# GCN aggregation: the one-hot window product is reoriented to 64-row windows, with an SBUF copy and a PE transpose before the add, a two-ahead one-hot, and new stage and linear-layer schedules

A Trainium2 kernel in raw Bass, reviewed for correctness before it was run.

## The reference

~~~python
import numpy as np
import jax
import jax.numpy as jnp
def _softmax(x, axis=-1):
    return jax.nn.softmax(x, axis=axis)
def _gelu(x):
    return jax.nn.gelu(x, approximate=True)
def _silu(x):
    return jax.nn.silu(x)
def _sigmoid(x):
    return jax.nn.sigmoid(x)
def _layernorm(x, axis=-1, eps=1e-05):
    m = jnp.mean(x, axis=axis, keepdims=True)
    v = jnp.var(x, axis=axis, keepdims=True)
    return (x - m) / jnp.sqrt(v + eps)
def _scatter_add(tgt, idx, src, axis=0):
    return tgt.at[idx].add(src)
def _segment_sum(src, seg, n):
    return jax.ops.segment_sum(src, seg, n)
kernel_name = 'mk_gnn_ffn_d1_gnn_r8_cf3b71'
def setup_inputs(seed: int=0):
    np.random.seed(seed)
    _w = jnp.asarray
    def _rec_inputs():
        import jax
        import jax.numpy as jnp
        _gk = jax.random.key(seed)
        x = -0.0002117 + 1 * jax.random.normal(jax.random.fold_in(_gk, 1), (12500, 256), jnp.float32)
        _s = jax.random.randint(jax.random.fold_in(_gk, 2), (100000,), 0, 12500, jnp.int32)
        _d = jax.random.randint(jax.random.fold_in(_gk, 3), (100000,), 0, 12500, jnp.int32)
        _loop = jnp.arange(12500, dtype=jnp.int32)
        src = jnp.concatenate([_s, _d, _loop])
        dst = jnp.concatenate([_d, _s, _loop])
        _o = jnp.argsort(dst, stable=True)
        src = src[_o]
        dst = dst[_o]
        return (x, src, dst)
    x, src, dst = _rec_inputs()
    def _L0_gnn_setup():
        import jax, jax.numpy as jnp
        import numpy as np
        N_NODES = 12500
        N_EDGES = 200000
        IN_CH = 256
        OUT_CH = 256
        BN_EPS = 1e-05
        def gcn_conv(x, W, b, src, dst, n_nodes):
            loop = jnp.arange(n_nodes)
            s = jnp.concatenate([src, loop])
            d = jnp.concatenate([dst, loop])
            ones = jnp.ones(s.shape[0], dtype=x.dtype)
            deg = jax.ops.segment_sum(ones, d, num_segments=n_nodes)
            dinv = jnp.where(deg > 0, jax.lax.rsqrt(deg), 0.0)
            norm = dinv[s] * dinv[d]
            xw = x @ W
            msg = xw[s] * norm[:, None]
            out = jax.ops.segment_sum(msg, d, num_segments=n_nodes)
            return out + b
        def batch_norm(x, gamma, beta):
            mean = jnp.mean(x, axis=0)
            var = jnp.mean(jnp.square(x - mean), axis=0)
            return (x - mean) * jax.lax.rsqrt(var + BN_EPS) * gamma + beta
        key = jax.random.key(seed)
        ks = jax.random.split(key, 8)
        x = jax.random.normal(ks[0], (N_NODES, IN_CH), dtype=jnp.float32)
        edge_index = jax.random.randint(ks[1], (2, N_EDGES), 0, N_NODES, dtype=jnp.int32)
        s1 = 1.0 / np.sqrt(IN_CH)
        s2 = 1.0 / np.sqrt(OUT_CH)
        W1 = jax.random.uniform(ks[2], (IN_CH, OUT_CH), jnp.float32, -s1, s1)
        b1 = jnp.zeros((OUT_CH,), jnp.float32)
        W2 = jax.random.uniform(ks[3], (OUT_CH, OUT_CH), jnp.float32, -s2, s2)
        b2 = jnp.zeros((OUT_CH,), jnp.float32)
        gamma1 = jnp.ones((OUT_CH,), jnp.float32)
        beta1 = jnp.zeros((OUT_CH,), jnp.float32)
        gamma2 = jnp.ones((OUT_CH,), jnp.float32)
        beta2 = jnp.zeros((OUT_CH,), jnp.float32)
        return {'x': x, 'edge_index': edge_index, 'W1': W1, 'b1': b1, 'W2': W2, 'b2': b2, 'gamma1': gamma1, 'beta1': beta1, 'gamma2': gamma2, 'beta2': beta2}
    _L0_gnn_all = _L0_gnn_setup()
    _L0_gnn_in = {k: v for k, v in _L0_gnn_all.items() if k in ('W1', 'b1', 'W2', 'b2', 'gamma1', 'beta1', 'gamma2', 'beta2')}
    del _L0_gnn_all
    def _L0_ffn_setup():
        import jax, jax.numpy as jnp
        import numpy as np
        E, D, H, TOP_K = (6, 256, 256, 2)
        ROUTER_H = D // 2
        key = jax.random.key(seed)
        ks = jax.random.split(key, 12)
        s = 1.0 / np.sqrt(D)
        sh = 1.0 / np.sqrt(H)
        sr = 1.0 / np.sqrt(ROUTER_H)
        return {'features': jax.random.normal(ks[0], (8, 512, D), dtype=jnp.float32), 'router_w1': jax.random.uniform(ks[1], (D, ROUTER_H), jnp.float32, -s, s), 'router_b1': jnp.zeros((ROUTER_H,), jnp.float32), 'router_w2': jax.random.uniform(ks[2], (ROUTER_H, E), jnp.float32, -sr, sr), 'router_b2': jnp.zeros((E,), jnp.float32), 'expert_w1': jax.random.uniform(ks[3], (E, D, H), jnp.float32, -s, s), 'expert_b1': jnp.zeros((E, H), jnp.float32), 'expert_w2': jax.random.uniform(ks[4], (E, H, H), jnp.float32, -sh, sh), 'expert_b2': jnp.zeros((E, H), jnp.float32), 'expert_w3': jax.random.uniform(ks[5], (E, H, D), jnp.float32, -sh, sh), 'expert_b3': jnp.zeros((E, D), jnp.float32)}
    _L0_ffn_all = _L0_ffn_setup()
    _L0_ffn_in = {k: v for k, v in _L0_ffn_all.items() if k in ('router_w1', 'router_b1', 'router_w2', 'router_b2', 'expert_w1', 'expert_b1', 'expert_w2', 'expert_b2', 'expert_w3', 'expert_b3')}
    del _L0_ffn_all
    return {'x': x, 'src': src, 'dst': dst, 'L0_gnn_W1': _L0_gnn_in['W1'], 'L0_gnn_b1': _L0_gnn_in['b1'], 'L0_gnn_W2': _L0_gnn_in['W2'], 'L0_gnn_b2': _L0_gnn_in['b2'], 'L0_gnn_gamma1': _L0_gnn_in['gamma1'], 'L0_gnn_beta1': _L0_gnn_in['beta1'], 'L0_gnn_gamma2': _L0_gnn_in['gamma2'], 'L0_gnn_beta2': _L0_gnn_in['beta2'], 'L0_ffn_router_w1': _L0_ffn_in['router_w1'], 'L0_ffn_router_b1': _L0_ffn_in['router_b1'], 'L0_ffn_router_w2': _L0_ffn_in['router_w2'], 'L0_ffn_router_b2': _L0_ffn_in['router_b2'], 'L0_ffn_expert_w1': _L0_ffn_in['expert_w1'], 'L0_ffn_expert_b1': _L0_ffn_in['expert_b1'], 'L0_ffn_expert_w2': _L0_ffn_in['expert_w2'], 'L0_ffn_expert_b2': _L0_ffn_in['expert_b2'], 'L0_ffn_expert_w3': _L0_ffn_in['expert_w3'], 'L0_ffn_expert_b3': _L0_ffn_in['expert_b3']}
def reference(x, src, dst, L0_gnn_W1, L0_gnn_b1, L0_gnn_W2, L0_gnn_b2, L0_gnn_gamma1, L0_gnn_beta1, L0_gnn_gamma2, L0_gnn_beta2, L0_ffn_router_w1, L0_ffn_router_b1, L0_ffn_router_w2, L0_ffn_router_b2, L0_ffn_expert_w1, L0_ffn_expert_b1, L0_ffn_expert_w2, L0_ffn_expert_b2, L0_ffn_expert_w3, L0_ffn_expert_b3):
    import jax
    import jax.numpy as jnp
    def _L0_gnn_ref(x, edge_index, W1, b1, W2, b2, gamma1, beta1, gamma2, beta2):
        import jax, jax.numpy as jnp
        import numpy as np
        N_NODES = 12500
        N_EDGES = 200000
        IN_CH = 256
        OUT_CH = 256
        BN_EPS = 1e-05
        def gcn_conv(x, W, b, src, dst, n_nodes):
            loop = jnp.arange(n_nodes)
            s = jnp.concatenate([src, loop])
            d = jnp.concatenate([dst, loop])
            ones = jnp.ones(s.shape[0], dtype=x.dtype)
            deg = jax.ops.segment_sum(ones, d, num_segments=n_nodes)
            dinv = jnp.where(deg > 0, jax.lax.rsqrt(deg), 0.0)
            norm = dinv[s] * dinv[d]
            xw = x @ W
            msg = xw[s] * norm[:, None]
            out = jax.ops.segment_sum(msg, d, num_segments=n_nodes)
            return out + b
        def batch_norm(x, gamma, beta):
            mean = jnp.mean(x, axis=0)
            var = jnp.mean(jnp.square(x - mean), axis=0)
            return (x - mean) * jax.lax.rsqrt(var + BN_EPS) * gamma + beta
        src, dst = (edge_index[0], edge_index[1])
        identity = x
        out = gcn_conv(x, W1, b1, src, dst, N_NODES)
        out = jax.nn.relu(batch_norm(out, gamma1, beta1))
        out = gcn_conv(out, W2, b2, src, dst, N_NODES)
        out = batch_norm(out, gamma2, beta2)
        out = jax.nn.relu(out + identity)
        return out
    def _L0_ffn_ref(features, router_w1, router_b1, router_w2, router_b2, expert_w1, expert_b1, expert_w2, expert_b2, expert_w3, expert_b3):
        import jax, jax.numpy as jnp
        import numpy as np
        E, D, H, TOP_K = (6, 256, 256, 2)
        ROUTER_H = D // 2
        rh = jax.nn.relu(features @ router_w1 + router_b1)
        expert_logits = jax.nn.softmax(rh @ router_w2 + router_b2, axis=-1)
        top_w, top_i = jax.lax.top_k(expert_logits, TOP_K)
        routing_weights = jax.nn.softmax(top_w, axis=-1)
        h1 = jax.nn.relu(jnp.einsum('bsd,edh->bseh', features, expert_w1) + expert_b1)
        h2 = jax.nn.relu(jnp.einsum('bseh,ehf->bsef', h1, expert_w2) + expert_b2)
        expert_out = jnp.einsum('bsef,efo->bseo', h2, expert_w3) + expert_b3
        sel = jnp.take_along_axis(expert_out, top_i[:, :, :, None], axis=2)
        combined = jnp.sum(sel * routing_weights[..., None], axis=2)
        return combined
    edge_index = jnp.stack([src, dst])
    x = x + _L0_gnn_ref(_layernorm(x, axis=-1), edge_index, L0_gnn_W1, L0_gnn_b1, L0_gnn_W2, L0_gnn_b2, L0_gnn_gamma1, L0_gnn_beta1, L0_gnn_gamma2, L0_gnn_beta2)
    x = x + _L0_ffn_ref(_layernorm(x, axis=-1)[None], L0_ffn_router_w1, L0_ffn_router_b1, L0_ffn_router_w2, L0_ffn_router_b2, L0_ffn_expert_w1, L0_ffn_expert_b1, L0_ffn_expert_w2, L0_ffn_expert_b2, L0_ffn_expert_w3, L0_ffn_expert_b3)[0]
    return x
_drawn_inputs = setup_inputs
def setup_inputs(seed=0):
    import zlib
    import numpy as np
    out = dict(_drawn_inputs(seed))
    spreads = {'L0_gnn_b1': (0.0, 0.8),
     'L0_gnn_b2': (0.0, 0.8),
     'L0_gnn_gamma1': (1.0, 0.2),
     'L0_gnn_beta1': (0.0, 0.1),
     'L0_gnn_gamma2': (1.0, 0.2),
     'L0_gnn_beta2': (0.0, 0.1),
     'L0_ffn_router_b1': (0.0, 0.363),
     'L0_ffn_router_b2': (0.0, 0.1),
     'L0_ffn_expert_b1': (0.0, 0.8),
     'L0_ffn_expert_b2': (0.0, 0.497),
     'L0_ffn_expert_b3': (0.0, 0.1)}
    factors = {}
    for name, (base, spread) in spreads.items():
        noise = np.random.default_rng([zlib.crc32(name.encode()), seed]).standard_normal(out[name].shape)
        drawn = base * np.exp(spread * noise) if base else spread * noise
        out[name] = jnp.asarray(drawn.astype(out[name].dtype))
    for name, factor in factors.items():
        out[name] = (out[name] * factor).astype(out[name].dtype)
    return out
~~~

## The kernel before

This version passed the check below.

Parts that the change does not touch are left out, as marked.

~~~python
from contextlib import ExitStack
import numpy as np
import concourse.bass as bass
from concourse import mybir
F32 = mybir.dt.float32
BF16 = mybir.dt.bfloat16
I32 = mybir.dt.int32
U32 = mybir.dt.uint32
ALU = mybir.AluOpType
ACT = mybir.ActivationFunctionType
AX = mybir.AxisListType
RMAX = bass.bass_isa.ReduceOp.max
RADD = bass.bass_isa.ReduceOp.add
P = 128
RB = 112
BPC = 4
CH = RB * BPC
EC = P
CPG = 4
GE = EC * CPG
WIN = 64
GWIN = 256
DCH = 16
TB = 2
TOK = P * TB
SLOTS = 8
BIG = float(1 << 20)
EPS = 1e-5
# ... lines 29 to 50 left out
def gnn_moe(nc, N, E, x, src, dst, W1, b1, W2, b2, gamma1, beta1, gamma2, beta2,
            rw1, rb1, rw2, rb2, ew1, eb1, ew2, eb2, ew3, eb3, out):
    D = x.shape[1]
    KH = D // P
    NX = ew1.shape[0]
    NCH, NG, NT, STRIDE = sizes(N, E)
    STRIDES = NG // STRIDE
    NPAD = NCH * CH
    NBLK = NCH * BPC
    NW = -(-NPAD // GWIN)
    WIDTH = max(NPAD, NW * GWIN)
    WMAX = NPAD - WIN
    TG = min(NT * P, NG + 32)
    TAIL = N - (NCH - 1) * CH
    PAIRS = NCH // 2
    PARTS = 3
    LOW = P // 2
    NHI = NPAD // LOW
    DSTEPS = NG * CPG // DCH
    DBASE = 4 if DSTEPS % 4 == 0 else 2
    HWIN = 12
    NBASE = DSTEPS // DBASE
    BASE_GROUPS = NG // NBASE
    LATE = 2 * min(4, NCH // 6, WIDTH // (2 * BPC * (D + 9)))
    EARLY = NCH - LATE
    ROW = D + 8
    XR = NPAD + TOK
    DUOS = [(a, b) for a in range(NX) for b in range(a + 1, NX)]
    NDUO = len(DUOS)
    TILES = (NPAD + NDUO * (TOK - 1)) // TOK
    TILES += TILES % 2
    LEVELS = -(-NPAD // TOK)
    assert D == 256 and 3 <= STRIDES <= NCH + 1 and PAIRS >= 4 and NPAD % P == 0 and NHI <= GWIN and LATE < EARLY // 2 and NHI >= 2 * HWIN and NHI % 2 == 0 and NHI // 2 <= P and 2 * (NHI + HWIN) <= 512 and DSTEPS >= 4 and NBLK <= P and NT <= 4 and 0 < TAIL <= CH and rw1.shape[1] == P and TILES <= GWIN and NX <= 8 and KH * TOK <= 512 and TB * D <= 512
    t_dram = [nc.dram_tensor(f"messages_{n}", (NPAD, PARTS * D), BF16, kind="Internal").ap() for n in (1, 2)]
    routed = nc.dram_tensor("routed_rows", (NDUO * XR + TOK, ROW), F32, kind="Internal").ap()
    w_dram = nc.dram_tensor("window_starts", (NT * P,), I32, kind="Internal").ap()
    dinv_dram = nc.dram_tensor("dinv_row", (NPAD,), F32, kind="Internal").ap()
    with ExitStack() as ctx:
        def sb(name, shape, dt=F32):
            return ctx.enter_context(nc.sbuf_tensor(name, shape, dt))
        def sem(name):
            return ctx.enter_context(nc.semaphore(name))
        def sems(name, n):
            return [sem(f"{name}{i}") for i in range(n)]
        acc = sb("acc", [P, KH, WIDTH])
        dinvT = sb("dinvT", [P, WIDTH])
        tables = sb("tables", [P, 2 * max(TG * CPG, KH * 2 * CH)])
        relT = tables[:, 0:TG * CPG]
        srcT = tables[:, TG * CPG:2 * TG * CPG]
        ring = sb("ring", [P, SLOTS * PARTS * D // 2])
        onehot_mem = sb("onehot_mem", [P, 2 * CPG * GWIN // 2])
        rows_mem = sb("rows_mem", [P, 4 * BPC * D])
        xbuf = rows_mem[:, 0:2 * BPC * D].rearrange("p (u b f) -> p u b f", u=2, b=BPC)
        rbuf = rows_mem[:, 2 * BPC * D:4 * BPC * D].rearrange("p (u b f) -> p u b f", u=2, b=BPC)
        wconv = sb("wconv", [P, 2, KH, D])
        vec = sb("vec", [P, 6, KH])
        ident = sb("ident", [P, P])
        iota_bf = sb("iota_bf", [P, GWIN], BF16)
        idx_stage = sb("idx_stage", [P, 2, SLOTS], I32)
        relk = sb("relk", [P, CPG])
        wrow = sb("wrow", [1, NT * P], I32)
        bnst = sb("bnst", [P, KH, NCH, 6])
        ln_part = sb("ln_part", [RB, 3, BPC])
        ln_mean = sb("ln_mean", [RB, NBLK])
        ln_rstd = sb("ln_rstd", [RB, NBLK])
        ln_tmp = sb("ln_tmp", [RB, 3, NBLK])
        dcol = sb("dcol", [RB, NBLK])
        dn = sb("dn", [NBLK, RB])
        wlo = sb("wlo", [P, NT])
        whi = sb("whi", [P, NT])
        w_int = sb("w_int", [P, NT], I32)
        flags = sb("flags", [P, 4])
        bad_int = sb("bad_int", [P, 1], I32)
        bn_mv = sb("bn_mv", [P, KH, 2])
        bn_sc = sb("bn_sc", [P, 4, KH])
        marker = sb("marker", [P, 2, 5])
        ps = ctx.enter_context(nc.psum_tensor("ps", [P, 8, 512], F32))
        accflat = acc[:, :, :].rearrange("p k n -> p (k n)")
        TE = NT * GE
        dst_i = accflat[:, 0:TE].bitcast(I32).rearrange("p (t e) -> p t e", t=NT)
        src_i = accflat[:, TE:2 * TE].bitcast(I32).rearrange("p (t e) -> p t e", t=NT)
        dst_f = accflat[:, 2 * TE:3 * TE].rearrange("p (t e) -> p t e", t=NT)
        src_f = accflat[:, 3 * TE:4 * TE].rearrange("p (t e) -> p t e", t=NT)
        tmp_f = accflat[:, 4 * TE:5 * TE].rearrange("p (t e) -> p t e", t=NT)
        iota_i = accflat[:, 5 * TE:5 * TE + GWIN].bitcast(I32)
        lent = [5 * TE + GWIN]
        def lend(n_bytes):
            a = accflat[:, lent[0]:lent[0] + n_bytes // 4]
# ... lines 139 to 162 left out
        PART = BPC * PARTS * D // 2
# ... lines 164 to 167 left out
        LATE_BLOCKS = LATE * BPC
# ... lines 169 to 188 left out
        EA, EB = 2 * KH * D + 2 * KH + 1, KH * D + D
# ... lines 190 to 213 left out
        XBUFS = len(xrow)
# ... lines 215 to 221 left out
        WX_CHUNKS = min(NCH, -(-NX * (EA + EB) // CH))
# ... lines 223 to 237 left out
        RANKS = 128
# ... lines 239 to 250 left out
        base_ready, deg_total, deg_checked, deg_flag, deg_kept, dg_turned = [
            sem(n) for n in ("base_ready", "deg_total", "deg_checked", "deg_flag", "deg_kept", "dg_turned")]
        dn_turned, root_wanted, root_done = sem("dn_turned"), sem("root_wanted"), sem("root_done")
        stat_x_in, stats_done = sems("stat_x_in", 2), sem("stats_done")
        late_in = sem("late_in")
        row_chain = sem("row_chain")
        dve_chain = sem("dve_chain")
        got = sems("got", SLOTS)
        stage_ready, chunks_used = sem("stage_ready"), sem("chunks_used")
        oh_fast, ev_fast = sems("oh_fast", 2), sems("ev_fast", 2)
        oh_gen, mm_gen, ev_gen, rk_gen = sems("oh_gen", 2), sems("mm_gen", 2), sems("ev_gen", 2), sems("rk_gen", 2)
        agg_done = sem("agg_done")
        x_in_sem = sems("x_in", 4)
        v_ready, v_turned, v_kept = sem("v_ready"), sem("v_turned"), sem("v_kept")
        hi_done, r1_done, mid_done, lo_done = sems("hi_done", 2), sems("r1_done", 2), sems("mid_done", 2), sems("lo_done", 2)
        stored = sems("stored", 4)
        lin_done, lin_scaled, lin_biased = sems("lin_done", 2), sems("lin_scaled", 2), sems("lin_biased", 2)
        bn_var, bn_sd, bn_ready = sem("bn_var"), sem("bn_sd"), sem("bn_ready")
        relu_done, y_ready, y_kept, y_turned = sem("relu_done"), sem("y_ready"), sem("y_kept"), sem("y_turned")
# ... lines 270 to 272 left out
        sh_done, ex_done, gap_done, e2_done = sem("sh_done"), sem("ex_done"), sem("gap_done"), sem("e2_done")
        xf_done, z_added = sems("xf_done", 2), sem("z_added")
        st_done, var_chain, xf_chain, route_chain = sem("st_done"), sem("var_chain"), sem("xf_chain"), sem("route_chain")
        pos_done = sem("pos_done")
        mb_ready, ranked, run_ready, rows_ready = sem("mb_ready"), sem("ranked"), sem("run_ready"), sem("rows_ready")
        routed_out = sems("routed_out", XBUFS)
        ln_bias_ready = sem("ln_bias_ready")
        masks_made, ones_made, counted, fill_ready, filled = sem("masks_made"), sem("ones_made"), sem("counted"), sem("fill_ready"), sem("filled")
        tiles_known, rows_in = sem("tiles_known"), sems("rows_in", 2)
        xh_ready, tile_turned, xT_done, expert_a, expert_b = sem("xh_ready"), sem("tile_turned"), sem("xT_done"), sem("expert_a"), sem("expert_b")
        l1_done, l2_done, l3_done = sem("l1_done"), sem("l2_done"), sem("l3_done")
        h1_act, h1_dve, h2_act, h2_dve = sem("h1_act"), sem("h1_dve"), sem("h2_act"), sem("h2_dve")
        y_biased, y_weighted, ids_ready, added = sem("y_biased"), sem("y_weighted"), sem("ids_ready"), sems("added", 2)
        NCONST = 2 + 6
        NROUTER, NEXPERT = 4, 4 * NX + 2 * KH
        GATHERS = NG * CPG
        L1, L2 = 0, 1
        def nodes(ap, t):
            return ap[bass.ds(t * CH, CH), :].rearrange("(b p) f -> p b f", p=RB)
        def in_pairs(eng, body, last=PAIRS):
            for u in range(2):
                body(u, u)
            if last > 1:
                with eng.Fori(1, last) as i:
                    for u in range(2):
                        body(i * 2 + u, u)
        def turned_rows(q):
            return ps[0:RB, 2 * q:2 * q + 2, :].rearrange("p a (b f) -> p (a b) f", b=2)
        def in_fours(eng, body, first=0, last=NCH):
            for t in range(first, 4):
                body(t, t % 4)
            if NCH > 8:
                with eng.Fori(1, NCH // 4 - 1) as i:
                    for q in range(4):
                        body(i * 4 + q, q)
            for t in range(max(NCH - 4, 4), last):
                body(t, t % 4)
        def strides(eng, fours, end, middle=None):
            per = STRIDE // 4
            def stride(g):
                at = 0
                if isinstance(g, int) and g == 0:
                    fours(0)
                    at = 1
                for upto, then in ((per // 2, middle), (per, end)):
                    if upto > at:
                        hold(eng)
                        with eng.Fori(at, upto) as i:
                            fours(g * per + i)
                        at = upto
# ... lines 323 to 355 left out
        def _(sp):
# ... lines 357 to 407 left out
            DINV_STEP = 2 * STRIDE * CPG // NCH
            def dinv_load(t):
                wait(sp, chunks_used, t * DINV_STEP)
                sp.dma_start(dinvT[:, bass.ds(t * CH, CH)], dinv_row[:, bass.ds(t * CH, CH)].to_broadcast([P, CH])).then_inc(dinv_in, 16)
            dinv_load(0)
# ... lines 413 to 417 left out
            in_fours(sp, y_store)
            sp.wait_ge(lin_scaled[1], NCH)
            with nc.allow_non_contiguous_dma(reason="small vectors, one feature a partition"):
                sp.dma_start(rw1_sb, rw1.rearrange("(k p) n -> p k n", p=P)).then_inc(router_in, 16)
# ... lines 422 to 453 left out
            def tile_load(s, u):
                wait(sp, y_biased, 3 * s - 5 if not isinstance(s, int) or s >= 2 else 0)
                hold(sp)
                at = sp.value_load(tile_at_int[0:1, bass.ds(s, 1)], min_val=0, max_val=NDUO * XR)
# ... lines 458 to 464 left out
        def _(pool):
            pool.memset(ident[:, :], 0.0).then_inc(ident_ready, 1)
            pool.iota(iota_i, pattern=[[1, GWIN]], base=0, channel_multiplier=0).then_inc(iota_ready, 1)
            pool.iota(group_i, pattern=[[P, NT]], base=0, channel_multiplier=1).then_inc(group_ready, 1)
            pool.wait_ge(ident_ready, 1)
# ... lines 470 to 473 left out
            pool.partition_all_reduce(flags[:, 1:2], flags[:, 0:1], P, RMAX).then_inc(span_all, 1)
            pool.wait_ge(deg_total, 1)
            pool.partition_all_reduce(deg_check[:, 1:2], deg_check[:, 0:1], P, RADD).then_inc(deg_checked, 1)
            def gathers(layer):
                done = layer * GATHERS
                for q in range(4):
                    pool.wait_ge(stored[q], 16 * (NCH // 4) * (layer + 1))
                def gather(i, u, first):
                    c0 = i * (2 * SLOTS) + u * SLOTS
                    pool.wait_ge(stage_ready, i * 2 + u + 1 + done // SLOTS)
                    for s in range(SLOTS):
                        wait(pool, chunks_used, c0 + s - SLOTS + 1 + done)
                        hold(pool)
                        pool.indirect_dma_start(
                            out=slots[:, s, :], out_offset=None, in_=t_dram[layer],
                            in_offset=bass.IndirectOffsetOnAxis(ap=idx_stage[:, u, s:s + 1], axis=0),
                        ).then_inc(got[s], 16)
                for u in range(2):
                    gather(0, u, True)
                if GATHERS > 2 * SLOTS:
                    with pool.Fori(1, GATHERS // (2 * SLOTS)) as i:
                        for u in range(2):
                            gather(i, u, False)
# ... lines 497 to 529 left out
            def put_rows(s, u):
                pool.wait_ge(y_weighted, s + 1)
                wait(pool, added[1 - u], 16 * TB * (half(s - 1, 1 - u) + 1) if not isinstance(s, int) or s > 0 else 0)
                hold(pool)
                for b in range(TB):
# ... lines 535 to 541 left out
        def _(act):
# ... lines 543 to 550 left out
            def row_stats(t, u):
# ... lines 552 to 566 left out
                hold(act)
                act.activation(ln_tmp[:, 0, bass.ds(t * BPC, BPC)], ln_part[:, 2, :], ACT.Copy, scale=1.0 / D).then_inc(stats_done, 1)
            in_pairs(act, row_stats, EARLY // 2)
            act.wait_ge(root_wanted, 1)
# ... lines 571 to 573 left out
            def v_high(t, q):
                act.wait_ge(v_ready, t + 1)
                wait(act, stored[q], 16 * (t // 4))
                hold(act)
                act.activation(v_parts[q][:, :, 0:D], v_row[q], ACT.Copy).then_inc(hi_done[0], 1)
            def v_middle(t, q):
                act.wait_ge(r1_done[0], t + 1)
                hold(act)
                act.activation(v_parts[q][:, :, D:2 * D], v_left[q], ACT.Copy).then_inc(mid_done[0], 1)
            def v_keep(t, q):
                act.wait_ge(v_turned, t + 1)
                hold(act)
                act.activation(acc[:, :, bass.ds(t * CH, CH)], ps[:, 2 * q:2 * q + KH, 0:CH], ACT.Copy).then_inc(v_kept, 1)
            def v_step(t, q):
                ends = isinstance(t, int)
                if not ends or t > 0:
                    v_middle(t - 1, (q - 1) % 4)
                if not ends or t + 1 < NCH:
                    v_high(t + 1, (q + 1) % 4)
                v_keep(t, q)
# ... lines 594 to 596 left out
            def aggregate(layer):
                done = layer * GATHERS
                def stage(i, u):
                    wait(act, chunks_used, (i - 1) * (2 * SLOTS) + u * SLOTS + SLOTS + done)
                    hold(act)
                    act.activation(idx_stage[:, u, :], srcidx[:, bass.ds(i * (2 * SLOTS) + u * SLOTS, SLOTS)],
                                   ACT.Copy).then_inc(stage_ready, 1)
                def stages(i):
                    for u in range(2):
                        stage(i, u)
                def add_bias(t):
                    act.wait_ge(lin_scaled[layer], t + 1)
                    hold(act)
                    for k in range(KH):
                        last = act.activation(acc[:, k, bass.ds(t * CH, CH)], lin_tmp[:, k, :], ACT.Identity,
                                              bias=vec[:, 3 * layer, k:k + 1])
                    last.then_inc(lin_biased[layer], 1)
                def stride_end(g):
                    if not isinstance(g, int) or g >= 3:
                        add_bias(g - 3)
                with act.If(bad == 0):
                    strides(act, stages, stride_end)
                    for t in range(max(STRIDES - 3, 0), NCH):
                        add_bias(t)
                with act.Else():
                    stages(0)
                    with act.Fori(1, NG // 4) as i:
                        stages(i)
                    with act.Fori(0, NCH) as t:
                        add_bias(t)
                act.wait_ge(bn_var, layer + 1)
                act.activation(bn_sc[:, 0, :], bn_sc[:, 1, :], ACT.Sqrt).then_inc(bn_sd, 1)
            act.wait_ge(src_kept, 1)
            act.wait_ge(consts_in, 16 * NCONST)
            act.wait_ge(flag_ready, 1)
            bad = act.value_load(bad_int[0:1, 0:1], min_val=0, max_val=1)
# ... lines 633 to 639 left out
            def y_step(t, q):
                ends = isinstance(t, int)
                if not ends or t > 0:
                    act.wait_ge(r1_done[1], t)
                    hold(act)
                    act.activation(y_parts[(q - 1) % 4][:, :, D:2 * D], turned_rows((q - 1) % 4), ACT.Copy).then_inc(mid_done[1], 1)
                act.wait_ge(y_turned, t + 1)
                wait(act, stored[q], 16 * (NCH // 4 + t // 4))
                hold(act)
                act.activation(y_parts[q][:, :, 0:D], turned_rows(q), ACT.Copy).then_inc(hi_done[1], 1)
                if not ends or t + 2 < NCH:
                    relu(t + 2)
            relu(0)
            relu(1)
            in_fours(act, y_step)
            act.wait_ge(r1_done[1], NCH)
            act.activation(y_parts[3][:, :, D:2 * D], turned_rows(3), ACT.Copy).then_inc(mid_done[1], 1)
            aggregate(L2)
            act.wait_ge(bn_ready, 2)
# ... lines 659 to 685 left out
            def keep_xfT(t):
                wait(act, rh_done, t)
                act.wait_ge(x_turned, t + 1)
                hold(act)
                act.activation(xfT, ps[:, 4:4 + KH, 0:CH], ACT.Copy).then_inc(xfT_done, 1)
            def router_hidden(t):
                wait(act, lg_mm, t)
# ... lines 693 to 731 left out
            def take_hidden(s, u, x, e):
# ... lines 733 to 737 left out
                hold(act)
                act.activation(we[u][x][:, 0:EA].unsqueeze(1), wx[:, bass.ds(e, 1), 0:EA], ACT.Copy).then_inc(expert_a, 1)
            def take_last(s, u, x, e):
                if not isinstance(s, int) or s > 1:
                    act.wait_ge(l3_done, 2 * s + x - 3)
                    act.wait_ge(y_biased, 3 * s - 4)
                hold(act)
                act.activation(we[u][x][:, EA:EA + EB].unsqueeze(1), wx[:, bass.ds(e, 1), EA:EA + EB], ACT.Copy).then_inc(expert_b, 1)
            def keep_xT(s):
                wait(act, l1_done, 4 * s)
                act.wait_ge(tile_turned, s + 1)
                hold(act)
                act.activation(xT, ps[:, 0, :].rearrange("p (k n) -> p k n", k=KH), ACT.Copy).then_inc(xT_done, 1)
            def hidden(layer, s, u, x):
                done, used, hT, out_sem = ((l1_done, (l2_done, 4 * s + 2 * x - 2), h1T, h1_act),
                                           (l2_done, (l3_done, 2 * s + x - 1), h2T, h2_act))[layer]
                if not isinstance(s, int) or s > 0:
                    wait(act, *used)
                act.wait_ge(done, 4 * s + 2 * x + 1)
                hold(act)
                bias = we[u][x][:, 2 * KH * D + layer * KH:2 * KH * D + layer * KH + 1]
# ... lines 759 to 783 left out
        def _(dve):
# ... lines 785 to 841 left out
            def deg_step(d, u, high, oh, before):
# ... lines 843 to 848 left out
                dve.tensor_tensor(oh, iota_rep[:, 0:width, :],
                                  high[:, here].unsqueeze(1).to_broadcast([P, width, DCH]), ALU.is_equal).then_inc(deg_onehot, 1)
            def fast_steps(b):
                for u in range(DBASE):
# ... lines 853 to 895 left out
            step(dve.reciprocal(ln_rstd[:, :], ln_rstd[:, :]))
            dve.wait_ge(flag_ready, 1)
            dve.wait_ge(w_row, 48)
            bad = dve.value_load(bad_int[0:1, 0:1], min_val=0, max_val=1)
            def aggregate(run):
                def sums(at, width):
                    return acc[:, :, bass.ds(at, width)]
                def partial(u, width):
                    return ps[:, 2 * u:2 * u + KH, 0:width]
                def product_done(n):
                    wait(dve, chunks_used, n * CPG + run * GATHERS if not isinstance(n, int) or n > 0 else 0)
                def make_onehot(g, u):
                    for j in range(CPG):
                        last = dve.tensor_scalar(onehot[:, u, j, 0:WIN], iota_bf[:, 0:WIN],
                                                 relT[:, bass.ds(g * CPG + j, 1)], None, ALU.is_equal)
                    last.then_inc(oh_fast[run], 1)
                def fast(g, u):
                    product_done(g)
                    hold(dve)
                    make_onehot(g + 1, 1 - u)
                    w = dve.value_load(wrow[0:1, bass.ds(g, 1)], min_val=0, max_val=WMAX)
                    product_done(g + 1)
                    wait(dve, ev_fast[run], g)
                    dve.tensor_tensor(sums(w, WIN), sums(w, WIN), partial(u, WIN), ALU.add).then_inc(ev_fast[run], 1)
                def general(g):
                    dve.wait_ge(rk_gen[run], g * (NW + 1) + 1)
                    hold(dve)
                    dve.tensor_copy(relk[:, :], relT[:, bass.ds(g * CPG, CPG)]).then_inc(rk_gen[run], 1)
                    with dve.Fori(0, NW) as k:
                        s = g * NW + k
                        dve.wait_ge(rk_gen[run], g * (NW + 1) + k + 2)
                        dve.wait_ge(mm_gen[run], s + 1)
                        hold(dve)
                        for j in range(CPG):
                            last = dve.tensor_scalar(onehot[:, 0, j, :], iota_bf[:, :], relk[:, j:j + 1], None, ALU.is_equal)
                        last.then_inc(oh_gen[run], 1)
                        dve.wait_ge(oh_gen[run], s + 1)
                        dve.tensor_scalar(relk[:, :], relk[:, :], float(GWIN), None, ALU.subtract).then_inc(rk_gen[run], 1)
                        dve.wait_ge(mm_gen[run], s + 2)
                        dve.wait_ge(ev_gen[run], s + 1)
                        hold(dve)
                        dve.tensor_tensor(sums(k * GWIN, GWIN), sums(k * GWIN, GWIN), partial(0, GWIN),
                                          ALU.add).then_inc(ev_gen[run], 1)
                    dve.memset(marker[:, run, 2:3], 0.0).then_inc(chunks_used, CPG)
                def scale(t, bank=4):
                    dve.wait_ge(dinv_in, 16 * NCH)
# ... lines 942 to 944 left out
                    part = dinvT[:, bass.ds(t * CH, CH)].unsqueeze(1).to_broadcast([P, KH, CH])
                    dve.tensor_tensor(lin_tmp, ps[:, bank:bank + KH, 0:CH], part, ALU.mult).then_inc(lin_scaled[run], 1)
                def stats(t, width=CH):
                    dve.wait_ge(lin_biased[run], t + 1)
                    hold(dve)
                    for k in range(KH):
                        last = dve.bn_stats(bnst[:, k, bass.ds(t, 1), :].rearrange("p o s -> p (o s)"),
                                            acc[:, k, bass.ds(t * CH, width)])
                    return last
                def fours(i):
                    for q in range(4):
                        fast(i * 4 + q, q % 2)
                def stride_end(g):
                    if not isinstance(g, int) or g >= 2:
                        scale(g - 2)
                    if not isinstance(g, int) or g >= 3:
                        stats(g - 3)
                with dve.If(bad == 0):
                    make_onehot(0, 0)
                    strides(dve, fours, stride_end)
                    dve.wait_ge(ev_fast[run], NG)
                    dve.memset(marker[:, run, 3:4], 0.0).then_inc(agg_done, 1)
                    for t in range(max(STRIDES - 2, 0), NCH):
                        if t > 0:
                            stats(t - 1)
                        scale(t, last_banks(t))
                with dve.Else():
                    dve.memset(marker[:, run, 0:1], 0.0).then_inc(mm_gen[run], 1)
                    dve.memset(marker[:, run, 1:2], 0.0).then_inc(ev_gen[run], 1)
                    dve.memset(marker[:, run, 4:5], 0.0).then_inc(rk_gen[run], 1)
                    with dve.Fori(0, NG) as g:
                        general(g)
                    dve.wait_ge(ev_gen[run], NG * NW + 1)
                    dve.memset(marker[:, run, 3:4], 0.0).then_inc(agg_done, 1)
                    scale(0)
                    with dve.Fori(1, NCH) as t:
                        stats(t - 1)
                        scale(t)
# ... lines 983 to 1059 left out
            VAR_STEPS, ROUTE_STEPS, PLACE_STEPS = 6, 21, 2
# ... lines 1061 to 1202 left out
            dve.tensor_copy(tile_at_int, tile_at).then_inc(tiles_known, 1)
            def hidden(layer, s, u, x):
                done, used, hT, out_sem = ((l1_done, (l2_done, 4 * s + 2 * x - 2), h1T, h1_dve),
                                           (l2_done, (l3_done, 2 * s + x - 1), h2T, h2_dve))[layer]
                if not isinstance(s, int) or s > 0:
                    wait(dve, *used)
                dve.wait_ge(done, 4 * s + 2 * x + 2)
                hold(dve)
                bias = we[u][x][:, 2 * KH * D + layer * KH + 1:2 * KH * D + layer * KH + 2]
# ... lines 1212 to 1220 left out
            def keep_ids(s, u):
# ... lines 1222 to 1232 left out
                dve.tensor_tensor(wsel[:, u, :, :], wterm[:, :, 0, :], wterm[:, :, 1, :], ALU.add).then_inc(ids_ready, 1)
            def weigh(s, u, x, terms, into, done):
                for b in range(TB):
                    last = dve.scalar_tensor_tensor(out=yrow[u][:, b, :], in0=terms[b], scalar=wsel[:, u, x, b:b + 1], in1=into[b],
                                                    op0=ALU.mult, op1=ALU.add)
                last.then_inc(done, 1)
            def biases(s, u):
                rows = [yrow[u][:, b, :] for b in range(TB)]
# ... lines 1241 to 1271 left out
        def _(pe):
            def turn(out, in_, last_sem=None):
                n = in_.shape[0]
                return pe.transpose(out, in_, ident[0:n, 0:n])
# ... lines 1276 to 1309 left out
            def deg_product(d, u, first=False, final=False):
                pe.wait_ge(deg_onehot, DSTEPS + d + 1)
                hold(pe)
                for j in range(DCH // 2):
                    last = pair_product(u, j, oh_hi[u], slice(0, NHI), first and j == 0, final and j == DCH // 2 - 1)
                last.then_inc(deg_summed, 1)
            with pe.If(uncounted == 1):
                for u in range(2):
                    deg_product(u, u, first=u == 0, final=False)
                if DSTEPS > 4:
                    with pe.Fori(1, DSTEPS // 2 - 1) as i:
                        for u in range(2):
                            deg_product(i * 2 + u, u)
# ... lines 1323 to 1327 left out
                    last = pe.matmul(ps[0:NHI // 2, NT + 1, c * LOW:(c + 1) * LOW],
                                     counted_in[:, j, :].rearrange("p (h c) -> p c h", c=2)[:, c, :],
                                     ident[:, :].rearrange("p (l j) -> p j l", j=2)[:, j, :], start=j == 0, stop=j == 1)
            last.then_inc(dg_turned, 1)
            pe.wait_ge(flag_ready, 1)
            pe.wait_ge(tables_ready, 1)
            bad = pe.value_load(bad_int[0:1, 0:1], min_val=0, max_val=1)
            def aggregate(run):
                done = run * GATHERS
                def product(u, ohu, j, s, width):
                    for k in range(KH):
                        for n in range(PARTS):
                            last = pe.matmul(ps[:, 2 * u + k, 0:width], slots[:, s, n * D + k * P:n * D + (k + 1) * P],
                                             onehot[:, ohu, j, 0:width], start=j == 0 and n == 0,
                                             stop=j == CPG - 1 and n == PARTS - 1)
                    return last
                def landed(s, use):
                    pe.wait_ge(got[s], 16 * (use + done // SLOTS + 1))
                def fast(i, q):
                    g, u = i * 4 + q, q % 2
                    pe.wait_ge(oh_fast[run], g + 1)
                    wait(pe, ev_fast[run], g - 1)
                    for j in range(CPG):
                        s = (q * CPG + j) % SLOTS
                        landed(s, i * 2 + (q * CPG + j) // SLOTS)
                        product(u, u, j, s, WIN).then_inc(chunks_used, 1)
                def general(i, u):
                    g = i * 2 + u
                    for j in range(CPG):
                        landed(u * CPG + j, i)
                    hold(pe)
                    with pe.Fori(0, NW) as k:
                        s = g * NW + k
                        pe.wait_ge(oh_gen[run], s + 1)
                        pe.wait_ge(ev_gen[run], s + 1)
                        for j in range(CPG):
                            last = product(0, 0, j, u * CPG + j, GWIN)
                        last.then_inc(mm_gen[run], 1)
                def lin_part(t, m, bank=4):
                    for k in range(KH):
                        last = pe.matmul(ps[:, bank + m, 0:CH], wconv[:, run, k, m * P:(m + 1) * P],
                                         acc[:, k, bass.ds(t * CH, CH)], start=k == 0, stop=k == KH - 1)
                    return last
                def lin_begin(t):
                    wait(pe, lin_scaled[run], t)
                    for m in range(KH - 1):
                        lin_part(t, m)
                def lin_finish(t):
                    lin_part(t, KH - 1).then_inc(lin_done[run], 1)
                def lin(t):
                    lin_begin(t)
                    lin_finish(t)
                def fours(i):
                    for q in range(4):
                        fast(i, q)
                def stride_end(g):
                    if not isinstance(g, int) or g >= 1:
                        pe.wait_ge(ev_fast[run], (g + 1) * STRIDE)
                        lin_begin(g - 1)
                def stride_middle(g):
                    if not isinstance(g, int) or g >= 2:
                        lin_finish(g - 2)
                with pe.If(bad == 0):
                    strides(pe, fours, stride_end, stride_middle)
                    lin_finish(STRIDES - 2)
                    for t in range(STRIDES - 1, NCH):
                        wait(pe, lin_scaled[run], t - 1)
                        for m in range(KH):
                            last = lin_part(t, m, last_banks(t))
                        last.then_inc(lin_done[run], 1)
                with pe.Else():
                    with pe.Fori(0, NG // 2) as i:
                        for u in range(2):
                            general(i, u)
                    pe.wait_ge(agg_done, run + 1)
                    lin(0)
                    with pe.Fori(1, NCH) as t:
                        lin(t)
            pe.wait_ge(dn_in, 32)
            turn(ps[0:RB, 7, 0:NBLK], dn[:, :]).then_inc(dn_turned, 1)
            def v_turn(t, q):
                pe.wait_ge(v_ready, t + 1)
                wait(pe, v_kept, t - 3)
                for b in range(BPC):
                    for k in range(KH):
                        last = turn(ps[:, 2 * q + k, b * RB:(b + 1) * RB], v_row[q][:, b, k * P:(k + 1) * P])
                last.then_inc(v_turned, 1)
            in_fours(pe, v_turn)
# ... lines 1416 to 1418 left out
            def y_turn(t, q):
                pe.wait_ge(y_ready, t + 1)
                wait(pe, lo_done[1], t - 3)
                for b in range(BPC):
                    for k in range(KH):
                        at = (b % 2) * D + k * P
                        last = turn(ps[0:RB, 2 * q + b // 2, at:at + P], ybuf[q % 2][:, k, b * RB:(b + 1) * RB])
                last.then_inc(y_turned, 1)
            in_fours(pe, y_turn)
# ... lines 1428 to 1500 left out
            def turn_tile(s, u):
# ... lines 1502 to 1507 left out
                last.then_inc(tile_turned, 1)
            def hidden(layer, s, u, x):
                if layer == 0:
                    pe.wait_ge(xT_done, s + 1)
                    pe.wait_ge(expert_a, 2 * s + x + 1)
                    for f in (h2_act, h2_dve):
                        wait(pe, f, 2 * s + x - 1 if not isinstance(s, int) or s > 0 else 0)
                    rhs, done = xT, l1_done
                else:
# ... lines 1517 to 1520 left out
                for m in range(KH):
                    for k in range(KH):
                        last = pe.matmul(ps[:, 1 + 2 * x + m, 0:TOK], w_of(u, x, layer, k, m * P, (m + 1) * P),
                                         rhs[:, k, :], start=k == 0, stop=k == KH - 1)
                    last.then_inc(done, 1)
            def rows_out(s, u, x):
                pe.wait_ge(h2_act, 2 * s + x + 1)
# ... lines 1528 to 1550 left out
_INS = ["x", "src", "dst", "L0_gnn_W1", "L0_gnn_b1", "L0_gnn_W2", "L0_gnn_b2", "L0_gnn_gamma1", "L0_gnn_beta1",
        "L0_gnn_gamma2", "L0_gnn_beta2", "L0_ffn_router_w1", "L0_ffn_router_b1", "L0_ffn_router_w2", "L0_ffn_router_b2",
        "L0_ffn_expert_w1", "L0_ffn_expert_b1", "L0_ffn_expert_w2", "L0_ffn_expert_b2", "L0_ffn_expert_w3", "L0_ffn_expert_b3"]
def kernel(**inputs):
# ... lines 1555 to 1563 left out
    for name in _INS:
# ... lines 1565 to 1571 left out
        args.append(nc.dram_tensor(f"in_{name}_dram", a.shape, _mybir.dt.from_np(a.dtype), kind="ExternalInput").ap())
    shape = (n_chunks * CH + P, inputs["x"].shape[1])
    args.append(nc.dram_tensor("out_0_dram", shape, _mybir.dt.float32, kind="ExternalOutput").ap())
# ... lines 1575 to 1578 left out
~~~

## The change

The fast path now uses the one-hot as the stationary operand and streams whole 256-wide message rows. Each bf16 part of a chunk then costs one matmul into a 64 x 256 window instead of two into feature-major halves. ScalarE copies the finished window to `win_rows`, TensorE transposes it into banks 2 and 3, and VectorE adds it into `acc`. One-hots are built two groups ahead, index staging is interleaved with the window copies, and the linear layer of a node chunk moves to the middle and end of a stride. Semaphores for the fast path count on through both layers, so the total number of semaphores does not change.

~~~diff
--- before.py
+++ after.py
@@ -123,8 +123,9 @@
         bad_int = sb("bad_int", [P, 1], I32)
         bn_mv = sb("bn_mv", [P, KH, 2])
         bn_sc = sb("bn_sc", [P, 4, KH])
         marker = sb("marker", [P, 2, 5])
+        win_rows = sb("win_rows", [WIN, 2, D])
         ps = ctx.enter_context(nc.psum_tensor("ps", [P, 8, 512], F32))
         accflat = acc[:, :, :].rearrange("p k n -> p (k n)")
         TE = NT * GE
         dst_i = accflat[:, 0:TE].bitcast(I32).rearrange("p (t e) -> p t e", t=NT)
@@ -256,9 +257,10 @@
         row_chain = sem("row_chain")
         dve_chain = sem("dve_chain")
         got = sems("got", SLOTS)
         stage_ready, chunks_used = sem("stage_ready"), sem("chunks_used")
-        oh_fast, ev_fast = sems("oh_fast", 2), sems("ev_fast", 2)
+        oh_fast, ev_fast = sem("oh_fast"), sem("ev_fast")
+        win_kept, win_turned = sem("win_kept"), sem("win_turned")
         oh_gen, mm_gen, ev_gen, rk_gen = sems("oh_gen", 2), sems("mm_gen", 2), sems("ev_gen", 2), sems("rk_gen", 2)
         agg_done = sem("agg_done")
         x_in_sem = sems("x_in", 4)
         v_ready, v_turned, v_kept = sem("v_ready"), sem("v_turned"), sem("v_kept")
@@ -285,8 +287,9 @@
         y_biased, y_weighted, ids_ready, added = sem("y_biased"), sem("y_weighted"), sem("ids_ready"), sems("added", 2)
         NCONST = 2 + 6
         NROUTER, NEXPERT = 4, 4 * NX + 2 * KH
         GATHERS = NG * CPG
+        STAGES = GATHERS // SLOTS + 2
         L1, L2 = 0, 1
         def nodes(ap, t):
             return ap[bass.ds(t * CH, CH), :].rearrange("(b p) f -> p b f", p=RB)
         def in_pairs(eng, body, last=PAIRS):
@@ -479,9 +482,9 @@
                 for q in range(4):
                     pool.wait_ge(stored[q], 16 * (NCH // 4) * (layer + 1))
                 def gather(i, u, first):
                     c0 = i * (2 * SLOTS) + u * SLOTS
-                    pool.wait_ge(stage_ready, i * 2 + u + 1 + done // SLOTS)
+                    pool.wait_ge(stage_ready, i * 2 + u + 1 + layer * STAGES)
                     for s in range(SLOTS):
                         wait(pool, chunks_used, c0 + s - SLOTS + 1 + done)
                         hold(pool)
                         pool.indirect_dma_start(
@@ -603,8 +606,18 @@
                                    ACT.Copy).then_inc(stage_ready, 1)
                 def stages(i):
                     for u in range(2):
                         stage(i, u)
+                def keep_window(g, u):
+                    act.wait_ge(chunks_used, (g + 1) * CPG + done)
+                    wait(act, win_turned, g - 1 + layer * NG if not isinstance(g, int) or g > 1 else 0)
+                    hold(act)
+                    act.activation(win_rows[:, u, :], ps[0:WIN, u, 0:D], ACT.Copy).then_inc(win_kept, 1)
+                def fours(i):
+                    for q in range(4):
+                        if q % 2:
+                            stage(i + 1, q // 2)
+                        keep_window(i * 4 + q, q % 2)
                 def add_bias(t):
                     act.wait_ge(lin_scaled[layer], t + 1)
                     hold(act)
                     for k in range(KH):
@@ -614,14 +627,15 @@
                 def stride_end(g):
                     if not isinstance(g, int) or g >= 3:
                         add_bias(g - 3)
                 with act.If(bad == 0):
-                    strides(act, stages, stride_end)
+                    stages(0)
+                    strides(act, fours, stride_end)
                     for t in range(max(STRIDES - 3, 0), NCH):
                         add_bias(t)
                 with act.Else():
                     stages(0)
-                    with act.Fori(1, NG // 4) as i:
+                    with act.Fori(1, NG // 4 + 1) as i:
                         stages(i)
                     with act.Fori(0, NCH) as t:
                         add_bias(t)
                 act.wait_ge(bn_var, layer + 1)
@@ -901,23 +915,22 @@
                 def sums(at, width):
                     return acc[:, :, bass.ds(at, width)]
                 def partial(u, width):
                     return ps[:, 2 * u:2 * u + KH, 0:width]
-                def product_done(n):
-                    wait(dve, chunks_used, n * CPG + run * GATHERS if not isinstance(n, int) or n > 0 else 0)
                 def make_onehot(g, u):
                     for j in range(CPG):
                         last = dve.tensor_scalar(onehot[:, u, j, 0:WIN], iota_bf[:, 0:WIN],
                                                  relT[:, bass.ds(g * CPG + j, 1)], None, ALU.is_equal)
-                    last.then_inc(oh_fast[run], 1)
+                    last.then_inc(oh_fast, 1)
                 def fast(g, u):
-                    product_done(g)
+                    dve.wait_ge(chunks_used, (g + 1) * CPG + run * GATHERS)
                     hold(dve)
-                    make_onehot(g + 1, 1 - u)
+                    make_onehot(g + 2, u)
                     w = dve.value_load(wrow[0:1, bass.ds(g, 1)], min_val=0, max_val=WMAX)
-                    product_done(g + 1)
-                    wait(dve, ev_fast[run], g)
-                    dve.tensor_tensor(sums(w, WIN), sums(w, WIN), partial(u, WIN), ALU.add).then_inc(ev_fast[run], 1)
+                    dve.wait_ge(win_turned, g + 1 + run * NG)
+                    wait(dve, ev_fast, g + run * NG if not isinstance(g, int) or g > 0 else 0)
+                    dve.tensor_tensor(sums(w, WIN), sums(w, WIN), ps[:, 2 + u, 0:KH * WIN].rearrange("p (k w) -> p k w", k=KH),
+                                      ALU.add).then_inc(ev_fast, 1)
                 def general(g):
                     dve.wait_ge(rk_gen[run], g * (NW + 1) + 1)
                     hold(dve)
                     dve.tensor_copy(relk[:, :], relT[:, bass.ds(g * CPG, CPG)]).then_inc(rk_gen[run], 1)
@@ -959,11 +972,12 @@
                         scale(g - 2)
                     if not isinstance(g, int) or g >= 3:
                         stats(g - 3)
                 with dve.If(bad == 0):
-                    make_onehot(0, 0)
+                    for u in range(2):
+                        make_onehot(u, u)
                     strides(dve, fours, stride_end)
-                    dve.wait_ge(ev_fast[run], NG)
+                    dve.wait_ge(ev_fast, NG * (run + 1))
                     dve.memset(marker[:, run, 3:4], 0.0).then_inc(agg_done, 1)
                     for t in range(max(STRIDES - 2, 0), NCH):
                         if t > 0:
                             stats(t - 1)
@@ -1333,25 +1347,36 @@
             pe.wait_ge(tables_ready, 1)
             bad = pe.value_load(bad_int[0:1, 0:1], min_val=0, max_val=1)
             def aggregate(run):
                 done = run * GATHERS
-                def product(u, ohu, j, s, width):
+                def product(j, s):
                     for k in range(KH):
                         for n in range(PARTS):
-                            last = pe.matmul(ps[:, 2 * u + k, 0:width], slots[:, s, n * D + k * P:n * D + (k + 1) * P],
-                                             onehot[:, ohu, j, 0:width], start=j == 0 and n == 0,
+                            last = pe.matmul(ps[:, k, 0:GWIN], slots[:, s, n * D + k * P:n * D + (k + 1) * P],
+                                             onehot[:, 0, j, 0:GWIN], start=j == 0 and n == 0,
                                              stop=j == CPG - 1 and n == PARTS - 1)
                     return last
                 def landed(s, use):
                     pe.wait_ge(got[s], 16 * (use + done // SLOTS + 1))
+                def turn_window(g, u):
+                    pe.wait_ge(win_kept, g + 1 + run * NG)
+                    wait(pe, ev_fast, g - 1 + run * NG if not isinstance(g, int) or g > 1 else 0)
+                    hold(pe)
+                    for k in range(KH):
+                        last = turn(ps[:, 2 + u, k * WIN:(k + 1) * WIN], win_rows[:, u, k * P:(k + 1) * P])
+                    last.then_inc(win_turned, 1)
                 def fast(i, q):
                     g, u = i * 4 + q, q % 2
-                    pe.wait_ge(oh_fast[run], g + 1)
-                    wait(pe, ev_fast[run], g - 1)
+                    pe.wait_ge(oh_fast, g + 1 + run * (NG + 2))
                     for j in range(CPG):
                         s = (q * CPG + j) % SLOTS
                         landed(s, i * 2 + (q * CPG + j) // SLOTS)
-                        product(u, u, j, s, WIN).then_inc(chunks_used, 1)
+                        for n in range(PARTS):
+                            last = pe.matmul(ps[0:WIN, u, 0:D], onehot[:, u, j, 0:WIN], slots[:, s, n * D:(n + 1) * D],
+                                             start=j == 0 and n == 0, stop=j == CPG - 1 and n == PARTS - 1)
+                        last.then_inc(chunks_used, 1)
+                    if not isinstance(g, int) or g > 0:
+                        turn_window(g - 1, 1 - u)
                 def general(i, u):
                     g = i * 2 + u
                     for j in range(CPG):
                         landed(u * CPG + j, i)
@@ -1360,9 +1385,9 @@
                         s = g * NW + k
                         pe.wait_ge(oh_gen[run], s + 1)
                         pe.wait_ge(ev_gen[run], s + 1)
                         for j in range(CPG):
-                            last = product(0, 0, j, u * CPG + j, GWIN)
+                            last = product(j, u * CPG + j)
                         last.then_inc(mm_gen[run], 1)
                 def lin_part(t, m, bank=4):
                     for k in range(KH):
                         last = pe.matmul(ps[:, bank + m, 0:CH], wconv[:, run, k, m * P:(m + 1) * P],
@@ -1379,20 +1404,21 @@
                     lin_finish(t)
                 def fours(i):
                     for q in range(4):
                         fast(i, q)
+                def stride_middle(g):
+                    if not isinstance(g, int) or g >= 2:
+                        pe.wait_ge(ev_fast, g * STRIDE + run * NG)
+                        lin_begin(g - 2)
                 def stride_end(g):
-                    if not isinstance(g, int) or g >= 1:
-                        pe.wait_ge(ev_fast[run], (g + 1) * STRIDE)
-                        lin_begin(g - 1)
-                def stride_middle(g):
                     if not isinstance(g, int) or g >= 2:
                         lin_finish(g - 2)
                 with pe.If(bad == 0):
                     strides(pe, fours, stride_end, stride_middle)
-                    lin_finish(STRIDES - 2)
-                    for t in range(STRIDES - 1, NCH):
-                        wait(pe, lin_scaled[run], t - 1)
+                    turn_window(NG - 1, (NG - 1) % 2)
+                    pe.wait_ge(ev_fast, NG * (run + 1))
+                    for t in range(STRIDES - 2, NCH):
+                        wait(pe, lin_scaled[run], t if t == STRIDES - 2 else t - 1)
                         for m in range(KH):
                             last = lin_part(t, m, last_banks(t))
                         last.then_inc(lin_done[run], 1)
                 with pe.Else():
~~~

## The check

The check is the build for the chip, then a run in the instruction-level simulator with its race detector on. The run must end, and the outputs must be finite and agree with the reference within bounds. The ways it can end:

A. it passes
B. a data race: two accesses to the same memory (SBUF, PSUM or DRAM) that nothing orders, a PSUM bank conflict among them
C. a semaphore race: a wait that different increments can meet, or an increment or clear that is not ordered with a wait and can change what the wait sees
D. deadlock or hang: instructions wait on each other for ever, whether the build finds the cycle, the simulator stops, or the run times out
E. NaN or inf turns up in an output or on the way
F. wrong values: finite, but they differ from the reference by more than the check allows
G. a read of memory that was never written or still holds another tile's data, or an access out of bounds
H. the build refuses the kernel: no space, an operand or instruction that the hardware rules do not allow, or a check of the builder such as low-precision accumulation
I. the chip stops the program with an error

## The review, before the run

Sizes: N = 12500 gives NCH = 28. There are 212500 edges in groups of 512, so NG should be 416, with STRIDE 16, STRIDES 26 and `per` 4. `sizes` is not shown, but with STRIDE a multiple of 4, `STRIDES <= NCH + 1` forces it to at least 16.

**Product banks 0 and 1.** PE writes bank `u` for group g, and ACT reads it after `chunks_used >= (g + 1) * CPG + done`. Group g+2 writes the same bank. Before it, `fast(g+1)` ran `turn_window(g)`, which waits for `win_kept >= g + 1 + run*NG`. ACT therefore reads one bank while PE writes the other.

**`win_rows`.** `keep_window(g)` waits for `win_turned >= g - 1`, so window g-2 has been transposed. Groups 0 and 1 of layer 2 skip this wait. Layer 1's last transposes precede its adds and `bn_var`, which ACT waited on.

**Transposed banks 2 and 3.** `turn_window(g)` waits for `ev_fast >= g - 1`, so add g-2 has left the bank. DVE waits for `win_turned >= g + 1`. Two fp32 transposes share one bank, as in `v_turn`, and nothing accumulates there.

**One-hots.** `make_onehot(g + 2, u)` follows `chunks_used >= (g+1)*CPG`, when product g has finished with slot u. Each layer adds NG + 2 to `oh_fast`, which matches `run * (NG + 2)`.

**Adds to `acc`.** The wait for `ev_fast >= g + run*NG` keeps overlapping windows in order on DVE.

**Stage counts.** ACT stages 2 + 2·104 = 210 times, and `STAGES` = 1664/8 + 2 = 210. The Else branch now runs to `NG // 4 + 1` and also gives 210. `stage(i+1, 0)` waits for 16i + 8 chunks, the same threshold as the window copy after it. The two surplus stages wait for GATHERS - 8 and GATHERS, so no gather still reads `idx_stage`.

**Deadlock.** The last window of a stride is transposed only in the next stride's first group. PE reaches that group after `lin_finish(g - 2)`, which has no wait, and its one-hot was made two groups earlier. `stride_middle(g)` waits for `g * STRIDE` adds after eight groups of stride g, so the transpose it depends on was already issued. DVE's `scale(g - 2)` needs `lin_finish(g - 2)` at PE's end of stride g, already passed. ACT's `add_bias(g - 3)` needs a scale from DVE's previous stride end. At the end, `turn_window(NG - 1)` precedes PE's wait for all adds.

**Linear chunks.** Chunk t starts after (t+2)·STRIDE adds, as before. In-loop calls cover t = 0..23 and the tail covers 24..27. The old code finished chunk 24 in bank 4 while DVE used `last_banks(24)`, so that value is 4. The new wait `lin_scaled >= 24` frees bank 4 first.

**Layouts and numerics.** The stationary one-hot is 128 x 64, the moving rows are 128 x 256 and the output is 64 x 256, which is 1 KiB of a bank. The transposes give 128 x 64 for each k, matching `acc[:, k, w]`. The bf16 parts still sum in fp32.

**General path.** `product(j, s)` still writes banks 0 and 1, which `partial(0, GWIN)` reads.

**Reads past the last group.** `relT` is read through group NG + 1, and `srcidx` through column 1679. A table half holds TG·CPG = 448·4 = 1792 columns. The old code already read group NG of `relT`. The fill of `srcT` is not shown, so this place deserves the least trust.

**SBUF.** The listed tensors come to about 209.6 KB per partition, and `win_rows` adds 2 KiB. The total of about 211.8 KB with padding is under about 208 KiB, the usable size the Trainium skill's SBUF page gives. It fits by about 1 KB, provided the omitted lines hold only views.

**Semaphores.** Four names replace four, and each new one has a single incrementing engine.

Chances: A 0.85, B 0.03, C 0.01, D 0.03, E 0.01, F 0.02, G 0.02, H 0.03, I 0.00.

Forecast: A

## The result

The version passed the check. It also gave the right result on a Trainium2 chip.

## Why

The run passed and the chip's result was right. No run with a part left out is shown, so the reasons below come from the code. The slips named are not run.

**Banks 0 and 1.** PE accumulates group g in `ps[0:WIN, u, 0:D]`, and ACT copies it out after `act.wait_ge(chunks_used, (g + 1) * CPG + done)`. Group g+2 opens the same bank again. In PE's order, `fast` for group g+1 comes first, and it ends in `turn_window(g)`, which starts with `pe.wait_ge(win_kept, g + 1 + run * NG)`. So ACT has left the bank before the next `start`. A `win_kept` target one lower would let PE write under ACT's read.

**`win_rows` and banks 2 and 3.** From group 2 of a layer on, and counted within the layer, ACT refills `win_rows[:, u]` only when `win_turned` is at least `g - 1`, that is, after transpose g-2, and PE refills bank `2 + u` only when `ev_fast` is at least `g - 1`, that is, after add g-2. DVE reads that bank after `dve.wait_ge(win_turned, g + 1 + run * NG)`. Each pair has two slots, and each of the two refill waits looks exactly two groups back.

**One-hots.** `make_onehot(g + 2, u)` overwrites the slot that product g read, so DVE first waits for `(g + 1) * CPG + run * GATHERS` chunks. The old threshold, `g * CPG`, was right for one group ahead; here, with no wait at all for g = 0, it would let `make_onehot(2, 0)` race with product 0. From group 1 on, the add of group g-1 has already waited for a transpose that PE issues after product g.

**Counts across layers.** `oh_fast` rises by NG + 2 a layer, and PE adds `run * (NG + 2)`. `ev_fast`, `win_kept` and `win_turned` rise by NG, and their waits add `run * NG` (`layer * NG` on ACT), save those that the first groups skip. ACT makes two opening stages and then two for each of the NG / 4 trips. With NG = 416, the value worked out in the review, that is 210, which equals `STAGES`. The other branch gives the same through `act.Fori(1, NG // 4 + 1)`. With the old offset `done // SLOTS`, 208, Pool's layer-2 waits would be two too low, and the surplus stages of layer 1 would satisfy the first two of them.

**Progress.** The last window of a stride is turned in the first group of the next one. In PE's order `lin_finish(g - 2)` stands before that group, and its shown body holds no wait. The one-hot of that group was made in DVE's `fast` one group before the stride's last, ahead of the wait in the last add. In `stride_middle` PE waits for `g * STRIDE + run * NG` adds. The last transpose those adds need was issued earlier in PE's own code. Had the wait stayed in `stride_end` with `(g + 1) * STRIDE`, PE would wait for an add whose transpose comes later in its own code.

**Linear chunks.** Inside the loop, chunk t starts after `(t + 2) * STRIDE` adds, as in the old schedule. At the tail PE runs `turn_window(NG - 1, ...)`, then waits for all adds. Chunk `STRIDES - 2` waits for `lin_scaled` to reach t, which frees bank 4 after the chunk before it.

**Entry into layer 2.** `y_turn` uses all eight banks. PE's first product waits in `landed`. The gathers behind it wait for every `stored[q]`, so the row parts have been made from those banks and stored.

**Layout.** The one-hot as stationary operand gives 64 x 256 rows, and two transposes give `[P, KH, WIN]`, the shape of `sums(w, WIN)`.

**Not settled.** The bodies of `hold`, `wait`, `last_banks`, `sizes` and `y_store`, the rest of `strides`, and the fill of the tables past group NG, are in lines left out. Nothing shown says that the `Else` branch ran. Nothing shows whether the change made the kernel faster.

## On a chip

The check counts a PSUM bank conflict as a data race, and it reported none. On the chip, the Trainium skill's "PSUM — Partial Sum Buffer" page says that such a collision raises an error, and that colliding readers mostly get wrong data. Here the chip run gave the right result too, so no sign of a collision showed for the branch and inputs that ran; for the other branch nothing is shown.

## The review in hindsight

The forecast was right. The step that decided it was working out each two-slot pair as a look-back of two groups, with the layer offsets put in as numbers: "Each layer adds NG + 2 to `oh_fast`, which matches `run * (NG + 2)`" and "`STAGES` = 1664/8 + 2 = 210". The second decisive step was placing the late transpose in PE's code order before asking whether the waits can be met.

One gap is real, though it cost nothing. The review treats banks 0 to 3 only inside `aggregate`. It does not say what frees them from `y_turn` and its readers before the first product of layer 2. The chain of `landed`, `got` and `stored` closes that; its waits are printed, though the body of `y_store` is not.

The SBUF sum rested on the omitted lines holding only views, and the review said so; the build settles that the kernel fits.

## What to carry to other kernels

When a stage is put into a software pipeline, recount for every buffer how many groups back each wait must look, since a deeper look-ahead can make an old threshold wrong. When a semaphore carries on across repeated passes, count the surplus increments at the ends, such as two extra one-hots or two extra stages, and put them into the offset. When work is delayed past a boundary, list in code order what the same engine waits for before it issues that work.
